# A change to a kernel

A Trainium2 kernel in raw Bass. Each change is traced through the code before it is run; then its result is given, and at the end why.

## The inputs

The reference program's inputs, by name, type and shape:

~~~text
x: float32 [4, 1024, 256]
ctx_1024: float32 [4, 77, 256]
fside_BxS_0: float32 [4, 1024]
mask_BxS2_bk0: bool [4, 77]
L0_xattn_ln_gamma: float32 [256]
L0_xattn_null_kv: float32 [2, 64]
L0_xattn_Wq: float32 [256, 512]
L0_xattn_Wkv: float32 [256, 1024]
L0_xattn_Wo: float32 [512, 256]
L0_xattn_out_gamma: float32 [256]
L0_xattn_w_gate: float32 [256, 8]
L0_xattn_w1: float32 [8, 256, 1024]
L0_xattn_w2: float32 [8, 1024, 256]
L0_ffn_gate_w: float32 [8, 256]
L0_ffn_W1: float32 [8, 256, 1024]
L0_ffn_b1: float32 [8, 1024]
L0_ffn_W2: float32 [8, 1024, 256]
L0_ffn_b2: float32 [8, 256]
L0_ffn_sW1: float32 [256, 1024]
L0_ffn_sb1: float32 [1024]
L0_ffn_sW2: float32 [1024, 256]
L0_ffn_sb2: float32 [256]
~~~

## The kernel

This version passes the check below. Parts that the changes do not touch are left out, as marked.

~~~python
from contextlib import ExitStack
import concourse.bass as bass
from concourse import mybir
F32 = mybir.dt.float32
I32 = mybir.dt.int32
U8 = mybir.dt.uint8
ALU = mybir.AluOpType
ACT = mybir.ActivationFunctionType
AX = mybir.AxisListType
ds = bass.ds
P = 128
B, N, D = 4, 1024, 256
KC = D // P
NCTX = 77
NK = NCTX + 1
H, DH = 8, 64
NQ = H * DH // P
SK = H * NK
PK = 640
PC = PK // P
E = 8
# ... lines 22 to 25 left out
T = B * N
NT = T // P
NP_ = NT // 2
TPB = N // P
R = 2 * P
RW = 272
# ... lines 32 to 35 left out
G2 = (2 * T + E * (R - 1)) // R
S2 = G2 * R
SPARE = 2 * P
S1ROWS = S1 + 2 * T
EPS = 1e-5
FMAX = 3.4028234663852886e38
RSQRT_SEED = 1597463007.0
def build(nc, io):
    with ExitStack() as ctx:
        def sb(name, shape, dt=F32):
            return ctx.enter_context(nc.sbuf_tensor(name, shape, dt))
        def sem(name):
            return ctx.enter_context(nc.semaphore(name))
        bank = [ctx.enter_context(nc.psum_tensor(f"bank{i}", [P, 512], F32)) for i in range(8)]
        xs1 = nc.dram_tensor("xs1", [S1ROWS, RW], F32).ap()
        xs2 = nc.dram_tensor("xs2", [S2, RW], F32).ap()
        xn2 = nc.dram_tensor("xn2", [T, D], F32).ap()
        acc1 = nc.dram_tensor("acc1", [T + SPARE, D], F32).ap()
        out = io["out"]
        X = sb("X", [P, NT, D])
        AR = sb("AR", [P, NT, RW])
        ident = sb("ident", [P, P])
# ... lines 58 to 62 left out
        iota_256k = sb("iota_256k", [P, NT // 2])
        iota_t = sb("iota_t", [P, G2])
        iota_e = sb("iota_e", [P, E])
# ... lines 66 to 69 left out
        ogam = sb("ogam", [P, D])
# ... lines 71 to 76 left out
        wg2 = sb("wg2", [P, KC, E])
# ... lines 78 to 84 left out
        VW = area2[:, :].rearrange("p (b c d) -> p b c d", b=B, c=PC)
# ... lines 86 to 91 left out
        ctxT = area3[:, 4096:4712].rearrange("p (k n) -> p k n", k=KC)
        score = [[area3[:, PK * (2 * i + u):PK * (2 * i + u + 1)] for u in range(2)] for i in range(2)]
        pT = [area3[:, PK * (4 + u):PK * (5 + u)].rearrange("p (c n) -> p c n", c=PC) for u in range(2)]
        b1b = [sb(f"b1b{i}", [P, FC]) for i in range(2)]
# ... lines 96 to 117 stand in the diff
        SCN = sb("SCN", [P, 2, E, NT])
        POS = sb("POS", [P, 2, NT, E])
# ... lines 120 to 145 stand in the diff
             "probT_ps", "probT_ready"))
        dve_self = sem("dve_self")
        rt_sub, rt_exp, rt_hot, rt_pos, rt_done = (sem(n) for n in ("rt_sub", "rt_exp", "rt_hot", "rt_pos", "rt_done"))
        rows_out, rows_out2 = sem("rows_out"), sem("rows_out2")
        x_rows = [sem(f"x_rows{i}") for i in range(2)]
        meta_in = [sem(f"meta_in{i}") for i in range(2)]
        w1_in = [sem(f"w1_in{i}") for i in range(2)]
        w2_in = [sem(f"w2_in{i}") for i in range(2)]
        shared_out = [sem(f"shared_out{i}") for i in range(2)]
        xT_ps, xT_ready, h_ps, h_ready, y_ps, y_ready, added1, added2 = (sem(n) for n in (
# ... lines 156 to 163 stand in the diff
        block = ctx.enter_context(nc.Block())
        def rows(dram, g, width=D):
            return dram[ds(g * R, R), 0:width].rearrange("(h p) d -> p h d", p=P)
        def run_steps(eng, step, lo, first, last, hi, chain=None, per=0):
            for s in range(lo, first):
                step(s, s % 2)
            with eng.Fori(first // 2, last // 2) as i:
                if chain:
                    chain.enter((i - first // 2) * per)
                step(2 * i, 0)
                step(2 * i + 1, 1)
                if chain:
                    chain.leave((last - first) // 2, per)
            for s in range(last, hi):
                step(s, s % 2)
        def wait_apart(eng, cell, own, n):
            eng.wait_ge(own, n)
            eng.tensor_tensor(cell[:, 1:2], cell[:, 0:1], cell[:, 0:1], ALU.add)
        class Chain:
            def __init__(self, eng, own):
                self.eng, self.own, self.n, self.base = eng, own, 0, 0
            def link(self, ins, scratch=None):
                ins.then_inc(self.own, 1)
                self.n += 1
                if scratch:
                    wait_apart(self.eng, scratch, self.own, self.base + self.n)
                else:
                    self.eng.wait_ge(self.own, self.base + self.n)
# ... lines 192 to 196 left out
        def known(s, least):
            return not isinstance(s, int) or s >= least
        def below(s, end):
            return not isinstance(s, int) or s < end
        @block.sync
        def _(sp):
            def par(dst, src):
                sp.dma_start(dst, src).then_inc(par_in, 16)
# ... lines 205 to 212 left out
            for b in range(B):
                sp.dma_start(X[:, b * TPB:(b + 1) * TPB, :],
                             io["x"][b * N:(b + 1) * N, :].rearrange("(t p) d -> p t d", p=P)).then_inc(x_in, 16)
            par(ogam[:], io["out_g"].partition_broadcast(P))
            par(sb2[:], io["sb2"].partition_broadcast(P))
            par(prob[:], io["probs"])
# ... lines 219 to 228 stand in the diff
                sp.dma_start(w2b[wb], io[name][ds(e, 1), :, :].rearrange("o p (c d) -> p (o c) d", c=FC)).then_inc(w2_in[wb], 16)
            sp.wait_ge(att_ps, NP_)
# ... lines 231 to 233 left out
            sp.wait_ge(rows_out, 16 * 2 * NT)
            def x_load(g, par, src):
                if known(g, 2):
                    sp.wait_ge(xT_ps, g - 1)
                sp.dma_start(xr[par][:], src).then_inc(x_rows[par], 16)
            for g in range(8):
                x_load(g, g % 2, rows(xs1, g))
            with sp.Fori(1, E // 2) as i:
                for h in range(2):
# ... lines 243 to 246 left out
                    for k in range(4):
                        x_load(8 * i + 4 * h + k, k % 2, rows(xs1, 8 * i + 4 * h + k))
            sp.wait_ge(h_ps, 4 * (G1 - 4))
            w1_load(0, "sW1", 0)
            sp.wait_ge(y_ps, G1 - 4)
# ... lines 252 to 267 stand in the diff
                sp.wait_ge(y_ready, G1 + t + 1)
                sp.dma_start(rows(out, t), y[par][:]).then_inc(shared_out[par], 16)
            def shared_step(t, par):
                x_load(G1 + t + 2, par, rows(xn2, t + 2))
                shared_store(t, par)
            run_steps(sp, shared_step, 0, 0, GS - 2, GS - 2)
            sp.wait_ge(rt_done, 2)
            sp.wait_ge(rows_out2, 16 * 2 * NT)
            def routed_w(t, wb):
# ... lines 277 to 281 left out
                sp.dma_start(b1b[wb][:], io["b1"][ds(e, 1), :, :].rearrange("o p c -> p (o c)")).then_inc(w1_in[wb], 16)
# ... lines 283 to 285 left out
                sp.dma_start(b2b[wb][:], io["b2"][ds(e, 1), :].broadcast_to([P, D])).then_inc(w2_in[wb], 16)
# ... lines 287 to 293 left out
            last = G2 - 2 - G2 % 2
            run_steps(sp, routed_step, 0, 2, last, G2 - 2)
            routed_w(G2 - 1, (G2 - 2) % 2)
            sp.wait_ge(added2, 32 * G2)
# ... lines 298 to 304 stand in the diff
            pe.wait_ge(par_in, 16 * NPAR)
            for kv in range(2):
                for q in range(NQ):
                    for k in range(KC):
# ... lines 309 to 313 left out
            for b in range(B):
                for k in range(KC):
                    n = b * KC + k
                    if n >= 2:
                        pe.wait_ge(m_ev, n - 1)
# ... lines 319 to 334 left out
            pe.wait_ge(m_ev, B * KC)
            pe.wait_ge(vw_ev, B * 3)
            pe.wait_ge(consts, NCONST)
            def transposes(dst, src, done):
                for u in range(2):
                    for k in range(KC):
                        last = nc.tensor.transpose(dst[:, (u * KC + k) * P:(u * KC + k + 1) * P],
# ... lines 342 to 348 stand in the diff
                    if known(s, 1) or u:
                        pe.wait_ge(score_ready, 2 * s + u)
                    for half in range(2):
                        for k in range(KC):
                            last = mm(bank[1 + half][:, 0:SK // 2], tT[:, u, k, :],
                                      MQ[:, ds(s // 4, 1), k, half * SK // 2:(half + 1) * SK // 2].rearrange("p b c -> p (b c)"),
# ... lines 355 to 400 stand in the diff
                mm(banks[1], ones[:], OH[:, 0:w, :, :].rearrange("p k j e -> p (k j e)"), start=True,
                   stop=True).then_inc(rt_pos, 1)
# ... lines 403 to 447 left out
            with pe.Fori(1, E // 2 - 1) as i:
                moe1_pair(i)
# ... lines 450 to 466 stand in the diff
                first_product(g, par, 0, 16 * 5 if isinstance(t, int) and t == 0 else None)
                if known(t, 1):
# ... lines 469 to 488 left out
        def _(act):
            A_ = nc.scalar.activation
            act.wait_ge(consts, NCONST)
            for dram, n in ((xs1, G1), (xs2, G2)):
                for h in range(2):
                    act.dma_start(dram[0:n * R, :].rearrange("(n h p) c -> h p n c", h=2, p=P)[h],
                                  fill[:, h, :].unsqueeze(1).broadcast_to([P, n, RW])).then_inc(filled, 16)
            act.dma_start(acc1[T:T + SPARE, :].rearrange("(h p) d -> p h d", p=P), fill[:, :, 0:D]).then_inc(filled, 16)
            act.dma_start(out[T:T + SPARE, :].rearrange("(h p) d -> p h d", p=P), fill[:, :, 0:D]).then_inc(filled, 16)
# ... lines 498 to 507 left out
            for n in range(B * 3):
                b, c = n // 3, 2 * (n % 3)
                w = min(2, PC - c)
# ... lines 511 to 541 stand in the diff
            route_exp(1)
            def x_turn(g, par):
# ... lines 544 to 546 left out
                A_(xT[par].rearrange("p k r -> p (k r)"), bank[0][:], ACT.Copy).then_inc(xT_ready, 1)
# ... lines 548 to 564 left out
            run_steps(act, moe1_step, 0, 2, G1 - 2, G1)
            def x2_tanh(s, par):
# ... lines 567 to 578 stand in the diff
                hidden(G1 + t, par, sb1)
            x_turn(G1, 0)
            run_steps(act, shared_step, 0, 2, GS, GS)
# ... lines 582 to 588 left out
        def _(v):
            ve = nc.vector
            chain = Chain(v, dve_self)
# ... lines 592 to 608 stand in the diff
            v.wait_ge(kv_ps, 1)
            for q in range(NQ):
                k = bank[q][:, 0:B * NCTX].rearrange("p (b n) -> p b n", b=B)
                ve.tensor_copy(KB[0:DH, :, q, 1:NK], k[0:DH])
                ve.tensor_copy(KB[DH:P, :, q, NK + 1:2 * NK], k[DH:P])
# ... lines 614 to 620 stand in the diff
                    last = ve.tensor_scalar(MQ[:, b, k, half * SK // 2:(half + 1) * SK // 2],
# ... lines 622 to 635 stand in the diff
                        v.wait_ge(probT_ps, 2 * (s - 2) + u + 1)
                    sc = score[par][u]
                    for half in range(2):
# ... lines 639 to 707 stand in the diff
                return a.unsqueeze(1).broadcast_to([P, NT, E])
# ... lines 709 to 715 left out
            def softmax(n):
                link(ve.tensor_reduce(mx, LG[:], AX.X, ALU.max))
                ve.tensor_tensor(RA[:], LG[:], bc(mx), ALU.subtract).then_inc(rt_sub, 1)
# ... lines 719 to 735 left out
            v.wait_ge(gate_ready, NP_)
# ... lines 737 to 774 left out
            ve.tensor_copy(t1, t0).then_inc(rt_done, 1)
# ... lines 776 to 782 left out
            def moe1_out(g, k, e):
# ... lines 784 to 787 left out
                scale_out(g, par, free, 16 * (g // 2 + 1), lambda u: meta[par][:, u, ds(e, 1)])
            for g in range(8):
                moe1_out(g, g, g // 4)
# ... lines 791 to 823 stand in the diff
            link(ve.scalar_tensor_tensor(RA[:], hot1, -2.0, RA[:], ALU.mult, ALU.add))
# ... lines 825 to 828 left out
            ve.tensor_tensor(OH[:, 0], OH[:, 0], OH[:, 1], ALU.add).then_inc(rt_hot, 1)
            both, hot1 = OH[:, 0], POS[:, 1]
            def shared_out_step(t, par):
                v.wait_ge(y_ps, G1 + t + 1)
                v.wait_ge(c_bias, t + 1)
                if known(t, 2):
                    v.wait_ge(shared_out[par], 16 * (t // 2))
                ve.tensor_tensor(y[par][:], bank[5 + par][:].rearrange("p (u d) -> p u d", u=2), X[:, ds(2 * t, 2), :],
                                 ALU.add).then_inc(y_ready, 1)
# ... lines 838 to 843 left out
            link(ve.tensor_tensor_scan(SCN[:, 0].rearrange("p e j -> p (e j)"), TO[:, 1].rearrange("p e j -> p (e j)"),
                                       tot.rearrange("p e j -> p (e j)"), 0.0, ALU.mult, ALU.add))
            count, tiles, end, start, off = (e8[:, i, :] for i in range(5))
# ... lines 847 to 855 stand in the diff
            link(ve.tensor_tensor(POS[:, 0], POS[:, 0], te(off), ALU.add))
            pick(p1, hot1, POS[:, 0])
            pick(p2, hot2, POS[:, 0])
            link(ve.tensor_copy(slot[0][:], p1))
# ... lines 860 to 869 stand in the diff
                g = M2 + t
                v.wait_ge(meta_in[par], 16 * (G1 // 2 + t // 2 + 1))
                link(ve.tensor_tensor(wsel[:], meta[par][:, :, 0:E], OHT[:, ds(t, 1), :].broadcast_to([P, 2, E]), ALU.mult))
# ... lines 873 to 886 left out
        def _(pool):
            po = nc.gpsimd
            tiles_done = pool.alloc_register("tiles_done")
            po.memset(area[:, 0:2496], 0.0).then_inc(kb_zero, 1)
            po.memset(area[:, 2496:6592], 0.0).then_inc(kb_zero, 1)
# ... lines 892 to 897 left out
            def iota(dst, pattern, base=0, mult=0, wait=False):
                const(po.iota(dst, pattern, base=base, channel_multiplier=mult, allow_small_or_imprecise_dtypes=True), wait)
# ... lines 900 to 915 left out
            po.memset(AR[:, :, CID:RW], 0.0).then_inc(kb_zero, 1)
            po.memset(seg1[:], 1.0).then_inc(kb_zero, 1)
            pool.wait_ge(kb_zero, 4)
# ... lines 919 to 943 stand in the diff
                        po.indirect_dma_start(dram, bass.IndirectOffsetOnAxis(ap=slot[k][:, j:j + 1], axis=0),
                                              AR[:, j, :], None).then_inc(done, 16)
            def scatter_add(dram, par, done):
# ... lines 947 to 958 stand in the diff
            def tile_step(n, dram, sums, first, done):
                def step(t, par):
                    if known(t, 2):
                        pool.wait_ge(done, 32 * (t - 1))
                    if below(t, n):
# ... lines 964 to 982 stand in the diff
            for i in range(2):
                pool.wait_ge(shared_out[i], 16 * GS // 2)
            run_steps(pool, tile_step(G2, xs2, out, M2, added2), 0, 2, G2 - G2 % 2, G2 + 1)
# ... lines 986 to 1028 left out
~~~

## The check

Each version is built for the chip and then run in the instruction-level simulator with its race detector on. The run must end, and the outputs must be finite and agree with the reference within bounds. A version can fail by a data race, a semaphore race, a deadlock, NaN or inf, wrong values, a read of memory that it has not written, or a refusal by the build. The simulator fills memory that was never written with NaN and refuses most reads of bytes that still belong to an earlier tile.

## Change 1, to the kernel above

~~~diff
--- before.py
+++ after.py
@@ -96,22 +96,23 @@
         b2b = [sb(f"b2b{i}", [P, D]) for i in range(2)]
         text = [sb(f"text{i}", [P, 2, D]) for i in range(2)]
         tT = sb("tT", [P, 2, KC, P])
-        z = sb("z", [P, 2, D])
+        z = [sb(f"z{i}", [P, 2, D]) for i in range(2)]
         act_a = [sb(f"act_a{i}", [P, 2, D]) for i in range(2)]
         aT = sb("aT", [P, 2, KC, P])
+        xnT = [aT, tT]
         smax = [sb(f"smax{u}", [P, H]) for u in range(2)]
         ssum = [sb(f"ssum{u}", [P, H]) for u in range(2)]
         srec = [sb(f"srec{u}", [P, H]) for u in range(2)]
-        st6 = sb("st6", [P, 4, 6])
-        mv_in = sb("mv_in", [P, 2, 2])
+        st6 = sb("st6", [P, 2, 6])
         mv_out = sb("mv_out", [P, 2, 2])
-        var = sb("var", [P, 6])
-        rstd = sb("rstd", [P, 6])
-        nwt = sb("nwt", [P, 6])
-        rsc = sb("rsc", [P, 2])
+        var = sb("var", [P, 2])
+        rstd = sb("rstd", [P, 2])
+        nwt = sb("nwt", [P, 2])
+        ln = sb("ln", [P, 7, NT])
         LG = sb("LG", [P, NT, E])
         RA = sb("RA", [P, NT, E])
         RB = sb("RB", [P, NT, E])
+        rows6 = RB[:, :, 0:6]
         RT = sb("RT", [P, NT, E])
         OH = sb("OH", [P, 2, NT, E])
         TO = sb("TO", [P, 2, E, NT])
@@ -120,26 +121,28 @@
         v32 = sb("v32", [P, 16, NT])
         m1c = sb("m1c", [P, B, E])
         slot = [sb(f"slot{k}", [P, NT], I32) for k in range(2)]
-        cmp = sb("cmp", [P, E, NT // 2])
+        cmp = TO[:].rearrange("p k e j -> p (k e j)")[:, 0:E * NT // 2].rearrange("p (e n) -> p e n", e=E)
         e8 = sb("e8", [P, 5, E])
         OHT = sb("OHT", [P, G2, E])
-        oht2 = sb("oht2", [P, G2, E])
+        oht2 = SCN[:].rearrange("p k e j -> p (k e j)")[:, 0:G2 * E].rearrange("p (t e) -> p t e", e=E)
         eidf = sb("eidf", [P, G2])
         eid = sb("eid", [P, G2], I32)
         cell_v = sb("cell_v", [P, 2])
-        xr = [sb(f"xr{i}", [P, 2, D]) for i in range(2)]
+        xr = text
         meta = [sb(f"meta{i}", [P, 2, E + 1]) for i in range(2)]
         y = [sb(f"y{i}", [P, 2, D]) for i in range(2)]
-        yb = sb("yb", [P, 2, D])
+        yb = z[0]
         wsel = sb("wsel", [P, 2, E])
         wv = sb("wv", [P, 2])
         x_in, par_in, filled, consts, kb_zero = sem("x_in"), sem("par_in"), sem("filled"), sem("consts"), sem("kb_zero")
         kv_ps, k_ev, v_ev, m_ps, m_ev, vw_ps, vw_ev, maskb_ready = (sem(n) for n in (
             "kv_ps", "k_ev", "v_ev", "m_ps", "m_ev", "vw_ps", "vw_ev", "maskb_ready"))
-        (text_ready, textT_ps, textT_ready, att_ps, z_ready, rstd_ready, tanh_ready, a_ready, text_kept, a_kept,
-         aT_ps, aT_ready, gate_ps, gate_ready, acc_init) = (sem(n) for n in (
+        (text_ready, textT_ps, textT_ready, att_ps, z_ready, rstd_ready, tanh_ready, a_ready,
+         aT_ps, aT_ready, gate_ps, gate_ready) = (sem(n) for n in (
              "text_ready", "textT_ps", "textT_ready", "att_ps", "z_ready", "rstd_ready", "tanh_ready", "a_ready",
-             "text_kept", "a_kept", "aT_ps", "aT_ready", "gate_ps", "gate_ready", "acc_init"))
+             "aT_ps", "aT_ready", "gate_ps", "gate_ready"))
+        text_kept = [sem(f"text_kept{i}") for i in range(2)]
+        a_kept = [sem(f"a_kept{i}") for i in range(2)]
         (score_ps, score_ready, max_ready, sub_ready, exp_ready, rec_ready, prob_ready, probT_ps,
          probT_ready) = (sem(n) for n in (
              "score_ps", "score_ready", "max_ready", "sub_ready", "exp_ready", "rec_ready", "prob_ready",
@@ -156,8 +159,8 @@
             "xT_ps", "xT_ready", "h_ps", "h_ready", "y_ps", "y_ready", "added1", "added2"))
         acc_in = [sem(f"acc_in{i}") for i in range(2)]
         xn_out = [sem(f"xn_out{i}") for i in range(2)]
-        c_tanh, c_norm, c_kept, c_bias, c_x, cT_ps, cT_ready, cg_ps, cg_ready = (sem(n) for n in (
-            "c_tanh", "c_norm", "c_kept", "c_bias", "c_x", "cT_ps", "cT_ready", "cg_ps", "cg_ready"))
+        c_tanh, c_norm, c_stat, c_bias, c_x, cT_ps, cT_ready, cg_ps, cg_ready = (sem(n) for n in (
+            "c_tanh", "c_norm", "c_stat", "c_bias", "c_x", "cT_ps", "cT_ready", "cg_ps", "cg_ready"))
         NPAR = 14
         NCONST = 12
         M2 = G1 + GS
@@ -219,10 +222,15 @@
             par(wg1[:], io["wg1"].rearrange("(k p) n -> p k n", p=P))
             par(wg2[:], io["wg2"].rearrange("(k p) n -> p k n", p=P))
             par(sb1[:], io["sb1"])
-            def init_step(s, _):
-                sp.wait_ge(a_kept, s + 1)
-                sp.dma_start(rows(acc1, s), AR[:, ds(2 * s, 2), 0:D]).then_inc(acc_init, 16)
-            run_steps(sp, init_step, 0, 0, NP_, NP_)
+            def copy_step(s, par):
+                if below(s, NP_):
+                    sp.wait_ge(text_ready, s + 1)
+                    sp.dma_start(AR[:, ds(2 * s, 2), 0:D], text[par][:]).then_inc(text_kept[par], 16)
+                if known(s, 3):
+                    sp.wait_ge(a_ready, s - 2)
+                    sp.dma_start(AR[:, ds(2 * s - 6, 2), 0:D], act_a[1 - par][:]).then_inc(a_kept[1 - par], 16)
+                    sp.dma_start(rows(acc1, s - 3), act_a[1 - par][:]).then_inc(a_kept[1 - par], 16)
+            run_steps(sp, copy_step, 0, 4, NP_, NP_ + 3)
             def w1_load(e, name, wb):
                 sp.dma_start(w1b[wb], io[name][ds(e, 1), :, :].rearrange("o p (k f) -> p (o k) f", k=KC)).then_inc(w1_in[wb], 16)
             def w2_load(e, name, wb):
@@ -252,16 +260,18 @@
             w2_load(0, "sW2", 0)
             sp.wait_ge(added1, 32 * G1)
             def acc_step(s, par):
-                if below(s, NP_):
-                    if known(s, 2):
-                        sp.wait_ge(c_x, s - 1)
-                    sp.dma_start(y[par][:], rows(acc1, s)).then_inc(acc_in[par], 16)
-                if known(s, 1):
-                    sp.wait_ge(c_norm, s)
-                    sp.dma_start(rows(xn2, s - 1), text[1 - par][:]).then_inc(xn_out[1 - par], 16)
-            run_steps(sp, acc_step, 0, 2, NP_, NP_ + 1)
+                if known(s, 2):
+                    sp.wait_ge(c_x, s - 1)
+                sp.dma_start(y[par][:], rows(acc1, s)).then_inc(acc_in[par], 16)
+            run_steps(sp, acc_step, 0, 2, NP_, NP_)
+            def xn_step(s, par):
+                sp.wait_ge(c_norm, s + 1)
+                sp.dma_start(rows(xn2, s), text[par][:]).then_inc(xn_out[par], 16)
+                sp.dma_start(AR[:, ds(2 * s, 2), 0:D], text[par][:]).then_inc(xn_out[par], 16)
+            run_steps(sp, xn_step, 0, 0, NP_, NP_)
             for i in range(2):
-                sp.wait_ge(xn_out[i], 16 * NP_ // 2)
+                sp.wait_ge(xn_out[i], 32 * NP_ // 2)
+            sp.wait_ge(cT_ps, NP_)
             for t in range(2):
                 x_load(G1 + t, t, rows(xn2, t))
             def shared_store(t, par):
@@ -298,7 +308,6 @@
             for i in range(2):
                 sp.wait_ge(shared_out[i], 16 * GS // 2)
             sp.wait_ge(filled, 16 * 6)
-            sp.wait_ge(acc_init, 16 * NP_)
         @block.tensor
         def _(pe):
             mm = nc.tensor.matmul
@@ -342,7 +351,7 @@
                                                    src[:, u, k * P:(k + 1) * P], ident[:])
                 last.then_inc(done, 1)
             def att_step(s, par):
-                A, Bs, C = below(s, NP_), known(s, 1) and below(s, NP_ + 1), known(s, 2)
+                A, Bs, C = known(s, 0) and below(s, NP_), known(s, 2) and below(s, NP_ + 2), known(s, 3)
                 def scores(u):
                     if u == 0:
                         pe.wait_ge(textT_ready, s + 1)
@@ -355,46 +364,48 @@
                                       start=(k == 0), stop=(k == KC - 1))
                     last.then_inc(score_ps, 1)
                 def prob_t(u):
-                    pe.wait_ge(prob_ready, 2 * (s - 1) + u + 1)
+                    pe.wait_ge(prob_ready, 2 * (s - 2) + u + 1)
                     for c in range(PC):
                         last = nc.tensor.transpose(bank[3 + c // 4][:, (c % 4) * P:(c % 4 + 1) * P],
-                                                   score[1 - par][u][:, c * P:(c + 1) * P], ident[:])
+                                                   score[par][u][:, c * P:(c + 1) * P], ident[:])
                     last.then_inc(probT_ps, 1)
                 def attend(u):
-                    pe.wait_ge(probT_ready, 2 * (s - 1) + u + 1)
-                    if u == 0 and known(s, 2):
-                        pe.wait_ge(z_ready, s - 1)
+                    pe.wait_ge(probT_ready, 2 * (s - 2) + u + 1)
+                    if u == 0 and known(s, 3):
+                        pe.wait_ge(z_ready, s - 2)
                     for c in range(PC):
                         last = mm(bank[5][:, u * D:(u + 1) * D], pT[u][:, c, :],
-                                  VW[:, ds((s - 1) // 4, 1), c, :].rearrange("p b d -> p (b d)"),
+                                  VW[:, ds((s - 2) // 4, 1), c, :].rearrange("p b d -> p (b d)"),
                                   start=(c == 0), stop=(c == PC - 1))
                     if u:
                         last.then_inc(att_ps, 1)
-                if A:
-                    pe.wait_ge(text_ready, s + 1)
-                    transposes(bank[0], text[par], textT_ps)
-                    scores(0)
                 if Bs:
                     prob_t(0)
+                if A:
+                    scores(0)
                 if C:
-                    pe.wait_ge(a_ready, s - 1)
-                    transposes(bank[6], act_a[par], aT_ps)
-                    pe.wait_ge(aT_ready, s - 1)
-                    if known(s, 3):
-                        pe.wait_ge(gate_ready, s - 2)
+                    pe.wait_ge(a_ready, s - 2)
+                    transposes(bank[6], act_a[1 - par], aT_ps)
+                if Bs:
+                    attend(0)
+                    prob_t(1)
+                if A:
+                    scores(1)
+                if C:
+                    pe.wait_ge(aT_ready, s - 2)
+                    if known(s, 4):
+                        pe.wait_ge(gate_ready, s - 3)
                     for u in range(2):
                         for k in range(KC):
                             last = mm(bank[7][:, u * E:(u + 1) * E], aT[:, u, k, :], wg1[:, k, :],
                                       start=(k == 0), stop=(k == KC - 1))
                     last.then_inc(gate_ps, 1)
-                if Bs:
-                    attend(0)
-                    prob_t(1)
-                if A:
-                    scores(1)
+                if below(s, NP_ - 1):
+                    pe.wait_ge(text_ready, s + 2)
+                    transposes(bank[0], text[1 - par], textT_ps)
                 if Bs:
                     attend(1)
-            run_steps(pe, att_step, 0, 4, 14, NP_ + 2)
+            run_steps(pe, att_step, -1, 6, 14, NP_ + 3)
             def count_slots(n, w, banks):
                 pe.wait_ge(rt_hot, n)
                 mm(banks[0], upper[:], OH[:, 0:w, :, :].rearrange("p k j e -> p (k j e)"), start=True, stop=True)
@@ -450,17 +461,21 @@
             moe1_pair(E // 2 - 1)
             second_product(G1 - 1, 1, 1, None)
             def x2_step(s, par):
-                pe.wait_ge(c_norm, s + 1)
-                transposes(bank[0], text[par], cT_ps)
-                pe.wait_ge(cT_ready, s + 1)
+                if below(s, NP_):
+                    pe.wait_ge(c_norm, s + 1)
+                    if known(s, 1):
+                        pe.wait_ge(cT_ready, s)
+                    transposes(bank[0] if par == 0 else bank[6], text[par], cT_ps)
                 if known(s, 1):
-                    pe.wait_ge(cg_ready, s)
-                for u in range(2):
-                    for k in range(KC):
-                        last = mm(bank[7][:, u * E:(u + 1) * E], aT[:, u, k, :], wg2[:, k, :],
-                                  start=(k == 0), stop=(k == KC - 1))
-                last.then_inc(cg_ps, 1)
-            run_steps(pe, x2_step, 0, 2, NP_, NP_)
+                    pe.wait_ge(cT_ready, s)
+                    if known(s, 2):
+                        pe.wait_ge(cg_ready, s - 1)
+                    for u in range(2):
+                        for k in range(KC):
+                            last = mm(bank[7][:, u * E:(u + 1) * E], xnT[1 - par][:, u, k, :], wg2[:, k, :],
+                                      start=(k == 0), stop=(k == KC - 1))
+                    last.then_inc(cg_ps, 1)
+            run_steps(pe, x2_step, 0, 2, NP_, NP_ + 1)
             def shared_step(t, par):
                 g = G1 + t
                 x_turn(g + 1, 1 - par)
@@ -511,31 +526,34 @@
                 act.wait_ge(vw_ps, n + 1)
                 A_(VW[:, b, c:c + w, :].rearrange("p c d -> p (c d)"), bank[4 + n % 4][:, 0:w * D], ACT.Copy).then_inc(vw_ev, 1)
             def att_step(s, par):
-                A, Bs, C = below(s, NP_), known(s, 1) and below(s, NP_ + 1), known(s, 2)
+                A, Bs, C = known(s, 0) and below(s, NP_), known(s, 2) and below(s, NP_ + 2), known(s, 3)
                 def prob_t(u):
-                    act.wait_ge(probT_ps, 2 * (s - 1) + u + 1)
+                    act.wait_ge(probT_ps, 2 * (s - 2) + u + 1)
                     A_(pT[u][:, 0:4, :].rearrange("p c n -> p (c n)"), bank[3][:], ACT.Copy)
                     A_(pT[u][:, 4, :], bank[4][:, 0:P], ACT.Copy).then_inc(probT_ready, 1)
-                if A:
-                    act.wait_ge(textT_ps, s + 1)
-                    A_(tT[:].rearrange("p u k n -> p (u k n)"), bank[0][:], ACT.Copy).then_inc(textT_ready, 1)
+                def exps(u):
+                    act.wait_ge(sub_ready, 2 * s + u + 1)
+                    A_(score[par][u][:, 0:SK], score[par][u][:, 0:SK], ACT.Exp).then_inc(exp_ready, 1)
                 if Bs:
                     prob_t(0)
                 if C:
-                    act.wait_ge(aT_ps, s - 1)
+                    act.wait_ge(aT_ps, s - 2)
                     A_(aT[:].rearrange("p u k n -> p (u k n)"), bank[6][:], ACT.Copy).then_inc(aT_ready, 1)
+                if A:
+                    exps(0)
                 if Bs:
                     prob_t(1)
+                if below(s, NP_ - 1):
+                    act.wait_ge(textT_ps, s + 2)
+                    A_(tT[:].rearrange("p u k n -> p (u k n)"), bank[0][:], ACT.Copy).then_inc(textT_ready, 1)
                 if A:
+                    exps(1)
+                if Bs:
+                    act.wait_ge(rstd_ready, s - 1)
                     for u in range(2):
-                        act.wait_ge(sub_ready, 2 * s + u + 1)
-                        A_(score[par][u][:, 0:SK], score[par][u][:, 0:SK], ACT.Exp).then_inc(exp_ready, 1)
-                if Bs:
-                    act.wait_ge(rstd_ready, s)
-                    for u in range(2):
-                        last = A_(z[:, u, :], z[:, u, :], ACT.Tanh, scale=rstd[:, 4 + u:5 + u])
+                        last = A_(z[par][:, u, :], z[par][:, u, :], ACT.Tanh, scale=rstd[:, u:u + 1])
                     last.then_inc(tanh_ready, 1)
-            run_steps(act, att_step, 0, 4, 14, NP_ + 2)
+            run_steps(act, att_step, -1, 6, 14, NP_ + 3)
             def route_exp(n):
                 act.wait_ge(rt_sub, n)
                 A_(RA[:], RA[:], ACT.Exp).then_inc(rt_exp, 1)
@@ -567,12 +585,12 @@
                 act.wait_ge(acc_in[par], 16 * (s // 2 + 1))
                 A_(y[par][:], y[par][:], ACT.Tanh).then_inc(c_tanh, 1)
             def x2_step(s, par):
-                if below(s, NP_ - 1):
-                    x2_tanh(s + 1, 1 - par)
                 act.wait_ge(cT_ps, s + 1)
-                A_(aT[:].rearrange("p u k n -> p (u k n)"), bank[0][:], ACT.Copy).then_inc(cT_ready, 1)
-            x2_tanh(0, 0)
-            run_steps(act, x2_step, 0, 2, NP_ - 2, NP_)
+                if known(s, 2):
+                    act.wait_ge(cg_ps, s - 1)
+                A_(xnT[par][:].rearrange("p u k n -> p (u k n)"), bank[0 if par == 0 else 6][:], ACT.Copy).then_inc(cT_ready, 1)
+            run_steps(act, x2_tanh, 0, 0, NP_, NP_)
+            run_steps(act, x2_step, 0, 2, NP_, NP_)
             route_exp(2)
             def shared_step(t, par):
                 x_turn(G1 + t + 1, 1 - par)
@@ -592,17 +610,28 @@
             link = chain.link
             scratch = cell_v
             link(ve.memset(cell_v[:], 0.0))
-            def rsqrt(c0, c1):
-                x, r, t = var[:, c0:c1], rstd[:, c0:c1], nwt[:, c0:c1]
+            def rsqrt(r, x, t):
                 link(ve.tensor_scalar(t.bitcast(I32), x.bitcast(I32), 1, None, ALU.logical_shift_right))
                 link(ve.tensor_scalar(r.bitcast(I32), t.bitcast(I32), -1.0, RSQRT_SEED, ALU.mult, ALU.add))
                 for k in range(3):
                     link(ve.scalar_tensor_tensor(t, r, -0.5, r, ALU.mult, ALU.mult))
                     link(ve.tensor_tensor(t, t, x, ALU.mult))
                     link(ve.scalar_tensor_tensor(r, t, 1.5, r, ALU.add, ALU.mult))
+            mean, r1, rsc, t_a, t_b, t_c, t_d = (ln[:, i, :] for i in range(7))
+            def row_stats(rows6):
+                m_e, v_e, m_o, v_o = (rows6[:, :, i] for i in (1, 2, 4, 5))
+                link(ve.tensor_tensor(t_a, m_e, m_o, ALU.subtract))
+                link(ve.tensor_tensor(t_b, m_e, m_o, ALU.add))
+                link(ve.tensor_scalar(mean, t_b, 0.5, None, ALU.mult))
+                link(ve.scalar_tensor_tensor(t_b, t_a, 0.25, t_a, ALU.mult, ALU.mult))
+                link(ve.tensor_tensor(t_c, v_e, v_o, ALU.add))
+                link(ve.scalar_tensor_tensor(t_a, t_c, 1.0 / D, t_b, ALU.mult, ALU.add))
+            def row(t):
+                return X[:, ds(t, 1), :].rearrange("p o d -> p (o d)")
+            def normed(t, u, dst):
+                return ve.tensor_scalar(dst, row(t), ln[:, 0, ds(t, 1)], ln[:, 1, ds(t, 1)], ALU.subtract, ALU.mult)
             v.wait_ge(par_in, 16 * NPAR)
             v.wait_ge(kb_zero, 2)
-            link(ve.memset(var[:], 1.0))
             link(ve.memset(maskb[:], 0.0))
             ve.tensor_scalar(maskb[:, :, 1:NK], mask8[:].rearrange("p (b n) -> p b n", b=B), FMAX, -FMAX, ALU.mult,
                              ALU.add).then_inc(maskb_ready, 1)
@@ -614,7 +643,10 @@
                 ve.tensor_copy(KB[0:DH, :, q, 0], nullc[0:DH, 0:1].broadcast_to([DH, B]))
                 last = ve.tensor_copy(KB[DH:P, :, q, NK], nullc[DH:P, 0:1].broadcast_to([DH, B]))
             last.then_inc(k_ev, 1)
+            v.wait_ge(x_in, 16 * B)
             for n in range(B * KC):
+                for t in range(NT // 8 * n, NT // 8 * (n + 1)):
+                    last = ve.bn_stats(rows6[:, t, :], X[:, t, :])
                 b, k = n // KC, n % KC
                 v.wait_ge(m_ps, n + 1)
                 for half in range(2):
@@ -622,14 +654,22 @@
                                             bank[2 * (n % 2) + half][:, 0:SK // 2], gcol[:, k:k + 1], float(DH) ** -0.5,
                                             ALU.mult, ALU.mult)
                 last.then_inc(m_ev, 1)
-            v.wait_ge(x_in, 16 * B)
+            v.wait_ge(m_ev, B * KC)
+            row_stats(rows6)
+            link(ve.tensor_scalar(t_b, t_a, EPS, None, ALU.add))
+            rsqrt(r1, t_b, t_c)
+            link(ve.tensor_scalar(t_a, t_a, 1.0 + EPS, EPS * EPS, ALU.mult, ALU.add))
+            rsqrt(t_d, t_a, t_c)
+            link(ve.tensor_tensor(t_a, r1, t_d, ALU.mult))
+            link(ve.tensor_tensor(rsc, t_a, t_b, ALU.mult))
             v.wait_ge(vw_ps, B * 3)
             for i in range(2):
                 for u in range(2):
                     link(ve.memset(score[i][u][:, SK:PK], 0.0))
             def att_step(s, par):
                 A, L = known(s, 0) and below(s, NP_), below(s, NP_ - 1)
-                Bs, C = known(s, 1) and below(s, NP_ + 1), known(s, 2)
+                M = known(s, 1) and below(s, NP_ + 1)
+                Bs, C = known(s, 2) and below(s, NP_ + 2), known(s, 3)
                 def mask_and_max(u):
                     v.wait_ge(score_ps, 2 * s + u + 1)
                     if known(s, 2):
@@ -639,69 +679,58 @@
                         c = slice(half * SK // 2, (half + 1) * SK // 2)
                         last = ve.scalar_tensor_tensor(
                             sc[:, c].rearrange("p (h n) -> p h n", n=NK),
-                            bank[1 + half][:, 0:SK // 2].rearrange("p (h n) -> p h n", n=NK), rsc[:, u:u + 1],
+                            bank[1 + half][:, 0:SK // 2].rearrange("p (h n) -> p h n", n=NK), ln[:, 2, ds(2 * s + u, 1)],
                             maskb[:, ds(s // 4, 1), :].broadcast_to([P, H // 2, NK]), ALU.mult, ALU.add)
                     last.then_inc(score_ready, 1)
                     v.wait_ge(score_ready, 2 * s + u + 1)
                     ve.tensor_reduce(smax[u][:], sc[:, 0:SK].rearrange("p (h n) -> p h n", n=NK), AX.X,
                                      ALU.max).then_inc(max_ready, 1)
-                if C:
-                    v.wait_ge(tanh_ready, s - 1)
-                    v.wait_ge(text_kept, s - 1)
-                    if known(s, 4):
-                        v.wait_ge(aT_ps, s - 3)
-                        v.wait_ge(a_kept, s - 3)
-                    ve.tensor_tensor(act_a[par][:], z[:], AR[:, ds(2 * s - 4, 2), 0:D], ALU.add).then_inc(a_ready, 1)
-                if A:
-                    mask_and_max(0)
-                if C:
-                    v.wait_ge(gate_ps, s - 1)
-                    ve.tensor_copy(LG[:, ds(2 * s - 4, 2), :], bank[7][:, 0:2 * E].rearrange("p (u e) -> p u e", u=2))\
-                      .then_inc(gate_ready, 1)
-                if L:
-                    for u in range(2):
-                        link(ve.bn_stats(st6[:, u, :], X[:, ds(2 * s + 2 + u, 1), :].rearrange("p o d -> p (o d)")), scratch)
-                        link(ve.bn_aggr(mv_in[:, u, :], st6[:, u, :]), scratch)
-                if A:
-                    mask_and_max(1)
-                if Bs:
-                    wait_apart(v, scratch, att_ps, s)
-                    for u in range(2):
-                        link(ve.bn_stats(st6[:, 2 + u, :], bank[5][:, u * D:(u + 1) * D]), scratch)
-                        link(ve.bn_aggr(mv_out[:, u, :], st6[:, 2 + u, :]), scratch)
-                    for u in range(2):
-                        last = ve.scalar_tensor_tensor(z[:, u, :], bank[5][:, u * D:(u + 1) * D], mv_out[:, u, 0:1], ogam[:],
-                                                       ALU.subtract, ALU.mult)
-                    last.then_inc(z_ready, 1)
-                if L:
-                    ve.tensor_scalar(var[:, 0:2], mv_in[:, :, 1], EPS, None, ALU.add)
-                    link(ve.tensor_scalar(var[:, 2:4], mv_in[:, :, 1], 1.0 + EPS, EPS * EPS, ALU.mult, ALU.add))
-                if Bs:
-                    link(ve.tensor_scalar(var[:, 4:6], mv_out[:, :, 1], EPS, None, ALU.add))
-                if L or Bs:
-                    rsqrt(0, 6)
-                if Bs:
-                    ve.tensor_copy(nwt[:, 4:6], rstd[:, 4:6]).then_inc(rstd_ready, 1)
+                def sums(u):
+                    v.wait_ge(exp_ready, 2 * s - 1 + u)
+                    link(ve.tensor_reduce(ssum[u][:], score[1 - par][u][:, 0:SK].rearrange("p (h n) -> p h n", n=NK), AX.X,
+                                          ALU.add))
+                    if known(s, 2):
+                        v.wait_ge(prob_ready, 2 * s - 3 + u)
+                    ve.reciprocal(srec[u][:], ssum[u][:]).then_inc(rec_ready, 1)
                 if L:
                     if known(s, 1):
                         v.wait_ge(textT_ps, s)
-                        v.wait_ge(text_kept, s)
+                        v.wait_ge(text_kept[1 - par], 16 * ((s - 1) // 2 + 1))
                     for u in range(2):
-                        last = ve.tensor_scalar(text[1 - par][:, u, :],
-                                                X[:, ds(2 * s + 2 + u, 1), :].rearrange("p o d -> p (o d)"),
-                                                mv_in[:, u, 0:1], rstd[:, u:u + 1], ALU.subtract, ALU.mult)
+                        last = normed(2 * s + 2 + u, u, text[1 - par][:, u, :])
                     last.then_inc(text_ready, 1)
-                    link(ve.tensor_tensor(rsc[:], rstd[:, 2:4], rstd[:, 0:2], ALU.mult))
-                    link(ve.tensor_tensor(rsc[:], rsc[:], var[:, 0:2], ALU.mult))
                 if A:
+                    mask_and_max(0)
+                if M:
+                    sums(0)
+                if A:
+                    mask_and_max(1)
+                if M:
+                    sums(1)
+                if C:
+                    v.wait_ge(gate_ps, s - 2)
+                    ve.tensor_copy(LG[:, ds(2 * s - 6, 2), :], bank[7][:, 0:2 * E].rearrange("p (u e) -> p u e", u=2))\
+                      .then_inc(gate_ready, 1)
+                if Bs:
+                    wait_apart(v, scratch, att_ps, s - 1)
                     for u in range(2):
-                        v.wait_ge(exp_ready, 2 * s + u + 1)
-                        link(ve.tensor_reduce(ssum[u][:], score[par][u][:, 0:SK].rearrange("p (h n) -> p h n", n=NK), AX.X,
-                                              ALU.add))
-                        if known(s, 1):
-                            v.wait_ge(prob_ready, 2 * s - 1 + u)
-                        ve.reciprocal(srec[u][:], ssum[u][:]).then_inc(rec_ready, 1)
-            run_steps(v, att_step, -1, 4, 14, NP_ + 2, chain, 2 * 25)
+                        last = ve.bn_stats(st6[:, u, :], bank[5][:, u * D:(u + 1) * D])
+                    link(last, scratch)
+                    for u in range(2):
+                        last = ve.bn_aggr(mv_out[:, u, :], st6[:, u, :])
+                    link(last)
+                    if known(s, 4):
+                        v.wait_ge(a_ready, s - 3)
+                    for u in range(2):
+                        last = ve.scalar_tensor_tensor(z[par][:, u, :], bank[5][:, u * D:(u + 1) * D], mv_out[:, u, 0:1],
+                                                       ogam[:], ALU.subtract, ALU.mult)
+                    last.then_inc(z_ready, 1)
+                    link(ve.tensor_scalar(var[:], mv_out[:, :, 1], EPS, None, ALU.add))
+                    if known(s, 3):
+                        v.wait_ge(tanh_ready, s - 2)
+                    rsqrt(rstd[:], var[:], nwt[:])
+                    ve.tensor_copy(nwt[:], rstd[:]).then_inc(rstd_ready, 1)
+            run_steps(v, att_step, -1, 6, 14, NP_ + 3, chain, 2 * 16)
             def bc(a):
                 return a.unsqueeze(2).broadcast_to([P, NT, E])
             def te(a):
@@ -791,33 +820,32 @@
             with v.Fori(1, E // 2) as i:
                 for k in range(8):
                     moe1_out(8 * i + k, k, 2 * i + k // 4)
-            def x2_step(s, par):
+            def x2_sum(s, par):
                 v.wait_ge(c_tanh, s + 1)
                 xp = X[:, ds(2 * s, 2), :]
                 ve.tensor_tensor(xp, xp, y[par][:], ALU.add).then_inc(c_x, 1)
                 wait_apart(v, scratch, c_x, s + 1)
                 for u in range(2):
-                    xu = X[:, ds(2 * s + u, 1), :].rearrange("p o d -> p (o d)")
-                    link(ve.bn_stats(st6[:, u, :], xu), scratch)
-                    link(ve.bn_aggr(mv_in[:, u, :], st6[:, u, :]), scratch)
-                link(ve.tensor_scalar(var[:, 0:2], mv_in[:, :, 1], EPS, None, ALU.add))
-                rsqrt(0, 2)
+                    last = ve.bn_stats(rows6[:, ds(2 * s + u, 1), :].rearrange("p o d -> p (o d)"), row(2 * s + u))
+                last.then_inc(c_stat, 1)
+            run_steps(v, x2_sum, 0, 0, NP_, NP_)
+            v.wait_ge(c_stat, NP_)
+            row_stats(rows6)
+            link(ve.tensor_scalar(t_b, t_a, EPS, None, ALU.add))
+            rsqrt(r1, t_b, t_c)
+            def x2_step(s, par):
+                if below(s, NP_):
+                    if known(s, 2):
+                        v.wait_ge(cT_ps, s - 1)
+                        v.wait_ge(xn_out[par], 32 * (s // 2))
+                    for u in range(2):
+                        last = normed(2 * s + u, u, text[par][:, u, :])
+                    last.then_inc(c_norm, 1)
                 if known(s, 2):
-                    v.wait_ge(cT_ps, s - 1)
-                    v.wait_ge(c_kept, s - 1)
-                    v.wait_ge(xn_out[par], 16 * (s // 2))
-                for u in range(2):
-                    xu = X[:, ds(2 * s + u, 1), :].rearrange("p o d -> p (o d)")
-                    last = ve.tensor_scalar(text[par][:, u, :], xu, mv_in[:, u, 0:1], rstd[:, u:u + 1], ALU.subtract, ALU.mult)
-                last.then_inc(c_norm, 1)
-                if known(s, 1):
-                    x2_logits(s - 1)
-            def x2_logits(s):
-                v.wait_ge(cg_ps, s + 1)
-                ve.tensor_copy(LG[:, ds(2 * s, 2), :], bank[7][:, 0:2 * E].rearrange("p (u e) -> p u e", u=2))\
-                  .then_inc(cg_ready, 1)
-            run_steps(v, x2_step, 0, 2, NP_, NP_, chain, 2 * 16)
-            x2_logits(NP_ - 1)
+                    v.wait_ge(cg_ps, s - 1)
+                    ve.tensor_copy(LG[:, ds(2 * s - 4, 2), :], bank[7][:, 0:2 * E].rearrange("p (u e) -> p u e", u=2))\
+                      .then_inc(cg_ready, 1)
+            run_steps(v, x2_step, 0, 2, NP_, NP_ + 2)
             v.wait_ge(cg_ready, NP_)
             softmax(2)
             top(RA[:], g1, hot1)
@@ -847,9 +875,9 @@
             link(ve.tensor_copy(count, SCN[:, 0, :, NT - 1]))
             link(ve.tensor_tensor(SCN[:, 0], SCN[:, 0], tot, ALU.subtract))
             link(ve.tensor_tensor(POS[:, 0], pos, SCN[:, 0].rearrange("p e j -> p j e"), ALU.add))
-            link(ve.tensor_tensor(cmp[:], iota_256k[:].unsqueeze(1).broadcast_to([P, E, NT // 2]),
+            link(ve.tensor_tensor(cmp, iota_256k[:].unsqueeze(1).broadcast_to([P, E, NT // 2]),
                                   count.unsqueeze(2).broadcast_to([P, E, NT // 2]), ALU.is_lt))
-            link(ve.tensor_reduce(tiles, cmp[:], AX.X, ALU.add))
+            link(ve.tensor_reduce(tiles, cmp, AX.X, ALU.add))
             link(ve.tensor_tensor_scan(end, ones[:, 0:E], tiles, 0.0, ALU.mult, ALU.add))
             link(ve.tensor_tensor(start, end, tiles, ALU.subtract))
             link(ve.tensor_scalar(off, start, float(R), None, ALU.mult))
@@ -860,10 +888,10 @@
             link(ve.tensor_copy(slot[1][:], p2))
             it = iota_t[:].unsqueeze(2).broadcast_to([P, G2, E])
             link(ve.tensor_tensor(OHT[:], it, start.unsqueeze(1).broadcast_to([P, G2, E]), ALU.is_ge))
-            link(ve.tensor_tensor(oht2[:], it, end.unsqueeze(1).broadcast_to([P, G2, E]), ALU.is_lt))
-            link(ve.tensor_tensor(OHT[:], OHT[:], oht2[:], ALU.mult))
-            link(ve.tensor_tensor(oht2[:], OHT[:], iota_e[:].unsqueeze(1).broadcast_to([P, G2, E]), ALU.mult))
-            link(ve.tensor_reduce(eidf[:], oht2[:], AX.X, ALU.add))
+            link(ve.tensor_tensor(oht2, it, end.unsqueeze(1).broadcast_to([P, G2, E]), ALU.is_lt))
+            link(ve.tensor_tensor(OHT[:], OHT[:], oht2, ALU.mult))
+            link(ve.tensor_tensor(oht2, OHT[:], iota_e[:].unsqueeze(1).broadcast_to([P, G2, E]), ALU.mult))
+            link(ve.tensor_reduce(eidf[:], oht2, AX.X, ALU.add))
             ve.tensor_copy(eid[:], eidf[:]).then_inc(rt_done, 1)
             run_steps(v, shared_out_step, 1, 2, GS, GS)
             def routed_out(t, par):
@@ -919,25 +947,25 @@
             po.memset(seg1[:].rearrange("p (s j) -> p s j", j=TPB)[:, :, 0:1], 0.0)
             po.iota(AR[:, :, CID:CID + 1].rearrange("p j o -> p (j o)").bitcast(I32), [[P, NT]], base=0, channel_multiplier=1)
             def att_step(s, par):
-                A, L, C = known(s, 0) and below(s, NP_), below(s, NP_ - 1), known(s, 2)
+                A, M, C = below(s, NP_), known(s, 1) and below(s, NP_ + 1), known(s, 3)
+                def heads(op, sc, col):
+                    sc = sc[:, 0:SK].rearrange("p (h n) -> p h n", n=NK)
+                    return po.tensor_tensor(sc, sc, col[:].unsqueeze(2).broadcast_to([P, H, NK]), op)
                 if C:
-                    pool.wait_ge(a_ready, s - 1)
-                    po.tensor_copy(AR[:, ds(2 * s - 4, 2), 0:D], act_a[par][:]).then_inc(a_kept, 1)
-                def heads(op, u, col):
-                    sc = score[par][u][:, 0:SK].rearrange("p (h n) -> p h n", n=NK)
-                    return po.tensor_tensor(sc, sc, col[u][:].unsqueeze(2).broadcast_to([P, H, NK]), op)
-                if A:
-                    for u in range(2):
+                    if known(s, 5):
+                        pool.wait_ge(aT_ps, s - 4)
+                        pool.wait_ge(a_kept[1 - par], 32 * ((s - 5) // 2 + 1))
+                    pool.wait_ge(text_kept[1 - par], 16 * ((s - 3) // 2 + 1))
+                    pool.wait_ge(tanh_ready, s - 2)
+                    po.tensor_tensor(act_a[1 - par][:], z[1 - par][:], AR[:, ds(2 * s - 6, 2), 0:D], ALU.add).then_inc(a_ready, 1)
+                for u in range(2):
+                    if A:
                         pool.wait_ge(max_ready, 2 * s + u + 1)
-                        heads(ALU.subtract, u, smax).then_inc(sub_ready, 1)
-                if L:
-                    pool.wait_ge(text_ready, s + 2)
-                    po.tensor_copy(AR[:, ds(2 * s + 2, 2), 0:D], text[1 - par][:]).then_inc(text_kept, 1)
-                if A:
-                    for u in range(2):
-                        pool.wait_ge(rec_ready, 2 * s + u + 1)
-                        heads(ALU.mult, u, srec).then_inc(prob_ready, 1)
-            run_steps(pool, att_step, -1, 4, 14, NP_ + 2)
+                        heads(ALU.subtract, score[par][u], smax[u]).then_inc(sub_ready, 1)
+                    if M:
+                        pool.wait_ge(rec_ready, 2 * s - 1 + u)
+                        heads(ALU.mult, score[1 - par][u], srec[u]).then_inc(prob_ready, 1)
+            run_steps(pool, att_step, 0, 6, NP_, NP_ + 3)
             def scatter_rows(dram, done):
                 for j in range(NT):
                     for k in range(2):
@@ -947,12 +975,12 @@
                 for u in range(2):
                     po.indirect_dma_start(dram, bass.IndirectOffsetOnAxis(ap=meta[par][:, u, E:E + 1].bitcast(I32), axis=0),
                                           y[par][:, u, :], None, compute_op=ALU.add).then_inc(done, 16)
-            pool.wait_ge(a_kept, NP_)
+            for i in range(2):
+                pool.wait_ge(a_kept[i], 32 * NP_ // 2)
             pool.wait_ge(rt_done, 1)
             pool.wait_ge(filled, 16 * 6)
             scatter_rows(xs1, rows_out)
             pool.wait_ge(rows_out, 16 * 2 * NT)
-            pool.wait_ge(acc_init, 16 * NP_)
             def meta_load(dram, g, par, base):
                 po.dma_start(meta[par][:], dram[ds(g * R, R), D:D + E + 1].rearrange("(h p) d -> p h d", p=P))\
                   .then_inc(meta_in[par], 16)
@@ -964,19 +992,19 @@
                         meta_load(dram, t, par, 0)
                     if known(t, 1):
                         pool.reg_mov(tiles_done, first + t)
-                        pool.wait_ge(a_kept, NP_)
+                        pool.wait_ge(rt_done, 1)
                         pool.wait_ge(y_ready, tiles_done)
                         scatter_add(sums, 1 - par, done)
                 return step
             run_steps(pool, tile_step(G1, xs1, acc1, 0, added1), 0, 2, G1, G1 + 1)
             pool.wait_ge(added1, 32 * G1)
-            def x2_step(s, par):
-                pool.wait_ge(c_norm, s + 1)
-                po.tensor_copy(AR[:, ds(2 * s, 2), 0:D], text[par][:]).then_inc(c_kept, 1)
+            pool.wait_ge(c_norm, NP_)
+            def x2_bias(s, par):
                 xp = X[:, ds(2 * s, 2), :]
                 po.tensor_tensor(xp, xp, sb2[:].unsqueeze(1).broadcast_to([P, 2, D]), ALU.add).then_inc(c_bias, 1)
-            run_steps(pool, x2_step, 0, 0, NP_, NP_)
-            pool.wait_ge(c_kept, NP_)
+            run_steps(pool, x2_bias, 0, 0, NP_, NP_)
+            for i in range(2):
+                pool.wait_ge(xn_out[i], 32 * NP_ // 2)
             pool.wait_ge(rt_done, 2)
             scatter_rows(xs2, rows_out2)
             pool.wait_ge(rows_out2, 16 * 2 * NT)
~~~

### Trace

1. The hunks, in diff order.
 - Buffers: `z` becomes two; `xnT = [aT, tT]`; `xr = text`; `yb = z[0]`; `cmp` lies in `TO`; `oht2` lies in `SCN`; `rows6` lies in `RB`; `ln` holds 7 rows of NT.
 - Semaphores: `text_kept` and `a_kept` become pairs fed by DMA; `acc_init` and `c_kept` go; `c_stat` arrives.
 - SP: `copy_step` (text and act_a to AR, act_a to acc1); `acc_step` and `xn_step` are split; a `cT_ps` wait is added.
 - PE: attention gains a stage and is reordered (banks 0 to 7); `x2_step` alternates banks 0 and 6.
 - ACT: the same extra stage; tanh moves into its own loop.
 - DVE: batched statistics; `sums` runs one step later; chain count 2*16.
 - Pool: the act_a add, sub and mult interleaved; copies to AR removed; `x2_bias`.

2. Aliases. G2 = (8192+2040)//256 = 39, so `oht2` needs 312 of SCN's 512 elements and is written after the last printed SCN read. `cmp` takes 128 elements of TO, after `tot` was subtracted. `yb` is first written after `gate_ready` reached NP_, which follows every `a_ready`, so z[0] has no reader left. All three close.

3. Statistics. Each n handles NT//8 = 4 tiles, and 8 trips give 32. `v.wait_ge(m_ev, B * KC)` follows the last of them on the same queue. The variance is (v_e+v_o)/D + 0.25(m_e-m_o)^2, right if slots 2 and 5 hold count times variance; the Trainium skill does not say. `rsc` = r1*t_d*(v+EPS) equals the old product. `rows6[:, ds(..), :]` merges a unit dim, as the `MQ[...]` operand does.

4. Does the chain count agree? In a loop step: two `sums` links, one bn_stats, one bn_aggr, one `var`, and rsqrt 2+9 = 11. That is 16, and 2*16 matches.

5. Is the new AR traffic ordered? The add at step s is tile s-3. At s=3 it waits `text_kept[0]` ≥ 16, tile 0's DMA. Could tile 2's DMA fill that count? DVE wrote text[0] for tile 2 only after `text_kept[0]` ≥ 16, so no. At s=5 the add waits `a_kept[0]` ≥ 32 and `aT_ps` ≥ 1, which covers both readers of act_a[0]. At s=18 the tile is 15. The final wait is 256 per parity. Closed.

6. PE and ACT in attention. At s=-1 PE transposes text[0] into bank 0. At s=0 `scores(0)` waits `textT_ready` 1, and tile 1's transpose comes after `scores(1)`, so neither bank 0 nor tT is overwritten early. Banks 3/4: `prob_t(1)` follows `attend(0)`, which waited for ACT's copy. Bank 5 waits `z_ready` s-2, tile s-3. Bank 7 waits `gate_ready` s-3. Score[par] at s waits `probT_ps` 2(s-2)+u+1. rstd waits `tanh_ready` s-2, z[par] waits `a_ready` s-3. All are matched.

7. Does anything deadlock? At a middle step s=8, Pool's add needs `tanh_ready` 6, from ACT step 7, which needs `rstd_ready` 6 at the end of DVE step 7. DVE step 7 needs `exp_ready` of tile 6 and `gate_ps` 5, both reachable from Pool step 7. ACT's `exps(1)` sits behind tile 9's transpose, which needs `text_ready` 10, issued at the start of DVE step 8. No cycle.

8. `smax[u]` is single per u. DVE writes it in `mask_and_max(u)` and Pool reads it in `heads(ALU.subtract, score[par][u], smax[u])`. In the old code DVE waited `exp_ready` 2s+u+1 inside the same step, so Pool's read was over. Now `sums(u)` for tile s-1 comes after `mask_and_max(u)` for tile s. What orders the new write after the old read?
 - s ≥ 2: the mask waits `probT_ps` 2(s-2)+u+1. PE issued that after `prob_ready` of the same count, and Pool step s-1 issues sub(s-1,u) before mult(s-2,u). The Trainium skill's GPSIMD page says each core starts instruction N+1 only after its own share of N, and completion needs all cores, so the read is over.
 - s=1, u=0: there is no `probT_ps` wait. `score_ps` 3 comes from PE after `textT_ready` 2. ACT step 0 runs `exps(0)` before that copy, and `exps(0)` waited `sub_ready` 1. Ordered.
 - s=1, u=1: DVE runs `mask_and_max(0)`, then `sums(0)` waiting `exp_ready` 1, then `mask_and_max(1)` waiting `score_ps` 4. PE's `scores(1)` adds only `score_ready` 3, a DVE increment. ACT's `exps(1)` for tile 0, the sole waiter on `sub_ready` 2, stands after the copy that gave `textT_ready` 2. `exp_ready` 2 is waited by DVE only in `sums(1)`, after the write. Pool's first mult comes in its step 1, after sub(1,0), and nothing on this path waits for it.

9. Could another route cover s=1, u=1? DVE step 1 also waits `textT_ps` 1 and `text_kept[0]` 16, which come from PE and an SP DMA. `text_kept` was formerly a Pool increment and is no longer one. PE step 1 has neither Bs nor C. So the tile 1 reduce into smax[1] has no printed order after Pool's tile 0 read. The distance in time may be comfortable, but no semaphore holds it.

10. `srec[u]`: `prob_ready` 2s-3+u covers tile s-2's read from s=2. At s=1 there is no earlier read. This closes.

11. Second layer. In x2, PE waits `cT_ready` s before reusing a bank written at s-2. ACT waits `cg_ps` s-1 before reusing xnT. DVE waits `xn_out[par]` 32*(s//2), both DMAs of s-2. Loading `xr` over text waits `cT_ps` NP_ and `xn_out`. Pool's bias waits `c_norm` NP_. `c_stat` NP_ covers the statistics. Nothing is open.

12. Forecast. The one fault found is the unordered DVE write of smax[1] for tile 1 against Pool's read of smax[1] for tile 0, absent of order on every schedule though perhaps apart in time. A race detector that follows semaphores should report it early in attention. Values would probably be right and no hang is expected, so the alternative is a pass.

Verdict before the run: it fails with a data race (chance of passing: 30 in 100).

### Result

The version failed with a data race.

~~~text
RaceCondition: Single-core race (core 0)
WRITE(smax1) without proper synchronization with prior op READ(smax1) which is Pool instruction #26, but this WRITE is only synchronized with Pool instructions through #25.
Prior Instruction I-5958 :  PL TensorTensor wait:S[max_ready]>=2 out=[dt.float32@area3_set+640:[[4712, 128], [1, 624]]] in=[dt.float32@area3_set+640:[[4712, 128], [1, 624]], dt.float32@smax1_set:[[8, 128], [1, 8], [0, 78]]] op=AluOpType.subtract  update:S[sub_ready]++1
Current Instruction I-4209 : DVE TensorReduce wait:S[score_ready]>=4 out=[dt.float32@smax1_set:[[8, 128], [1, 8]]] in=[dt.float32@area3_set+1920:[[4712, 128], [78, 8], [1, 78]]] op=AluOpType.max axis=AxisListType.X  update:S[max_ready]++1
~~~

## Trying a fix

Steps 8 and 9 found this: `smax1` at s=1, u=1. The READ is Pool's tile 0 subtract (`max_ready`>=2, Pool #26, where DVE is ordered only through #25); the WRITE is DVE's tile 1 reduce (`score_ready`>=4). The repair makes DVE wait for that subtract's own `sub_ready`.

~~~diff
--- before.py
+++ after.py
@@ -683,4 +683,6 @@
                             maskb[:, ds(s // 4, 1), :].broadcast_to([P, H // 2, NK]), ALU.mult, ALU.add)
                     last.then_inc(score_ready, 1)
+                    if known(s, 1):
+                        v.wait_ge(sub_ready, 2 * s - 1 + u)
                     v.wait_ge(score_ready, 2 * s + u + 1)
                     ve.tensor_reduce(smax[u][:], sc[:, 0:SK].rearrange("p (h n) -> p h n", n=NK), AX.X,
~~~

Count 2s-1+u is the subtract of tile s-1, half u: 2 at the reported place. It depends only on work of DVE steps before s, so no cycle arises, and no `link` is added, so 2*16 still holds. Uncounted later increments follow in Pool's order, as for ACT's existing waits. The main risk is a second fault in the later phases or left-out lines, which the early stop hid. Chance of passing: 72 in 100.

The patched version passed the check.

The run confirms that the added wait on `sub_ready` closes the race and that nothing behind it fails in the simulator; the patched version was not run on a chip.

The patch cures the fault. By step 8 the wait repeats an order already held, except at s=1, u=1, where it gives up only the unsafe overlap of tile 1's reduce with tile 0's subtract. No other printed place needs it.

## Why change 1 failed

The Trainium skill's architecture overview states the rule: engines run in parallel and synchronize only through semaphores. Distance in time is no order. In the passing kernel, `v.wait_ge(exp_ready, 2 * s + u + 1)` closed each step for both u before the next reduce, and so protected `smax` too. Without it, a late Pool could subtract tile 1's maximum from tile 0's scores on a chip; not run.

The trace in hindsight. The forecast was right; steps 8 and 9 decided it.

Recounted: 39 and 312 in step 2, 16 links in step 4, 256 in step 5, and the wait values in steps 6, 7 and 10 hold.

Step 3 rests on an assumed layout of `bn_stats`. Step 2 rests partly on lines left out, namely the later uses of `yb` and what `tot` names.

The patched version keeps those lines, the aliases, the chain count and the reordered attention, so its pass settles the doubts in steps 2 and 3 for the check only.

To carry over. When a wait moves later or goes, check every buffer whose reuse this wait also ordered, directly or through other engines. Test separately the trips where a guard such as `known(s, 2)` drops another wait that orders the same reuse, and each u.
